# A change to a kernel

A Trainium2 kernel in raw Bass. Each change is traced through the code before it is run; then its result is given, and at the end why.

## The inputs

From the reference program:

~~~python
kernel_name = 'mk_seq_preln_d1_jaxref_r8_ea6a46'
_drawn_inputs = setup_inputs
def setup_inputs(seed: int=0):
    np.random.seed(seed)
    _w = jnp.asarray
    def _L0_attn_setup():
        import jax, jax.numpy as jnp
        import numpy as np
        NQ, NKV, HD, SW = (32, 8, 64, 64)
        QM = NQ // NKV
        def _rope_tables(L):
            inv_freq = (1.0 / 1024.0) ** jnp.linspace(0.0, 1.0, HD // 4)
            inv_freq = jnp.concatenate([inv_freq, jnp.zeros(HD // 4)])
            theta = jnp.arange(L, dtype=jnp.float32)[:, None] * inv_freq[None, :]
            return (jnp.cos(theta), jnp.sin(theta))
        def _apply_rope(x, cos, sin):
            x1, x2 = jnp.split(x, 2, axis=-1)
            return jnp.concatenate([x1 * cos + x2 * sin, -x1 * sin + x2 * cos], axis=-1)
        key = jax.random.key(seed)
        k1, k2, k3 = jax.random.split(key, 3)
        B, L, D = (1, 256, 256)
        x = jax.random.normal(k1, (B, L, D), jnp.float32)
        W_qkv = jax.random.normal(k2, (D, (NQ + 2 * NKV) * HD), jnp.float32) * 0.02
        W_out = jax.random.normal(k3, (NQ * HD, D), jnp.float32) * 0.02
        s = jnp.zeros((1, NKV, QM), jnp.float32)
        return {'x': x, 'W_qkv': W_qkv, 'W_out': W_out, 's': s}
    _L0_attn_in = _L0_attn_setup()
    def _L0_ffn_setup():
        import math
        import jax, jax.numpy as jnp
        import numpy as np
        NUM_EXPERTS = 8
        TOP_K = 2
        CAP_FACTOR = 1.25
        D_MODEL = 256
        D_HIDDEN = 1024
        B, S = (4, 256)
        key = jax.random.key(seed)
        ks = jax.random.split(key, 6)
        x = jax.random.normal(ks[0], (B, S, D_MODEL), dtype=jnp.float32)
        gating_w = jax.random.normal(ks[1], (D_MODEL, NUM_EXPERTS), dtype=jnp.float32) * (1.0 / math.sqrt(D_MODEL))
        w1 = jax.random.normal(ks[2], (NUM_EXPERTS, D_MODEL, D_HIDDEN), dtype=jnp.float32) * (1.0 / math.sqrt(D_MODEL))
        b1 = jnp.zeros((NUM_EXPERTS, D_HIDDEN), dtype=jnp.float32)
        w2 = jax.random.normal(ks[3], (NUM_EXPERTS, D_HIDDEN, D_MODEL), dtype=jnp.float32) * (1.0 / math.sqrt(D_HIDDEN))
        b2 = jnp.zeros((NUM_EXPERTS, D_MODEL), dtype=jnp.float32)
        return {'x': x, 'gating_w': gating_w, 'w1': w1, 'b1': b1, 'w2': w2, 'b2': b2}
    _L0_ffn_in = _L0_ffn_setup()
    _d = {'L0_attn_x': _L0_attn_in['x'], 'L0_attn_W_qkv': _L0_attn_in['W_qkv'], 'L0_attn_W_out': _L0_attn_in['W_out'], 'L0_attn_s': _L0_attn_in['s'], 'L0_ffn_gating_w': _L0_ffn_in['gating_w'], 'L0_ffn_w1': _L0_ffn_in['w1'], 'L0_ffn_b1': _L0_ffn_in['b1'], 'L0_ffn_w2': _L0_ffn_in['w2'], 'L0_ffn_b2': _L0_ffn_in['b2']}
    _x0 = _d['L0_attn_x']
    _d['L0_attn_x'] = jax.random.normal(jax.random.fold_in(jax.random.key(seed), 1), (4, 512, 256), dtype=_x0.dtype)
    del _x0
    return _d
def setup_inputs(seed=0):
    import zlib
    import numpy as np
    out = dict(_drawn_inputs(seed))
    spreads = {'L0_attn_s': (0.0, 0.1), 'L0_ffn_b1': (0.0, 0.1), 'L0_ffn_b2': (0.0, 0.1)}
    factors = {}
    for name, (base, spread) in spreads.items():
        noise = np.random.default_rng([zlib.crc32(name.encode()), seed]).standard_normal(out[name].shape)
        drawn = base * np.exp(spread * noise) if base else spread * noise
        out[name] = jnp.asarray(drawn.astype(out[name].dtype))
    for name, factor in factors.items():
        out[name] = (out[name] * factor).astype(out[name].dtype)
    return out
~~~

## The kernel

This version passes the check below. Parts that the changes do not touch are left out, as marked.

~~~python
from contextlib import ExitStack
import concourse.bass as bass
from concourse import mybir
from concourse.alu_op_type import AluOpType as ALU
F32 = mybir.dt.float32
F32R = mybir.dt.float32r
U32 = mybir.dt.uint32
ACT = mybir.ActivationFunctionType
AX = mybir.AxisListType.X
P = 128
B, L, D = 4, 512, 256
T = B * L
TILES = T // P
TPB = L // P
KC = D // P
NKV, QM, HD = 8, 4, 64
NQ = NKV * QM
GROUPS = B * NKV
BAND = 64
GW = QM * HD + 2 * HD
RH = HD // 4
PAIRS = QM // 2
UNITS = QM * TPB
E, HID, CAP, TOPK = 8, 1024, 640, 2
HC = HID // P
SLOTT = CAP // P
HALF = CAP // 2
EPS = 1e-5
SCALE = HD ** -0.5
MASKED = -3.0e38
NOWHERE = 1.0e6
LAG = 4
RING = 8
def moe_layer(nc, x, w_qkv, w_out, sink, gate_w, w1, b1, w2, b2, rope, out):
    ctx = ExitStack()
    with ctx:
        slot_rows = nc.dram_tensor("slot_rows", (E * CAP, D), F32, kind="Internal").ap()
        expert_rows = nc.dram_tensor("expert_rows", (E * CAP, D), F32, kind="Internal").ap()
        def sem(name):
            return ctx.enter_context(nc.semaphore(name))
        def sb(name, shape, dt=F32, c=ctx):
            return c.enter_context(nc.sbuf_tensor(name, shape, dt))
        banks = [ctx.enter_context(nc.psum_tensor(f"bank{i}", [P, 512], F32)) for i in range(8)]
        FFN2 = banks[4:8] + banks[3:4]
        SCORE, TURN = banks[0:2], banks[2:4]
        OUT, PROJ, QTURN, KTURN = banks[4], banks[5], banks[6], banks[7]
        x_sb = sb("x_sb", [P, TILES, D])
        identity = sb("identity", [P, P])
        stats = sb("stats", [P, TPB, 6])
        mean_var = sb("mean_var", [P, TPB, 2])
        var_eps = sb("var_eps", [P, TPB])
        std = sb("std", [P, TPB])
        rstd0 = sb("rstd0", [P, TPB])
        newton = sb("newton", [P, TPB])
        rstd = sb("rstd", [P, TPB])
        gate_sb = sb("gate_sb", [P, KC, E])
        xn2 = sb("xn2", [P, TPB, D])
        x2T = sb("x2T", [P, TPB * KC, P])
        before = sb("before", [P, P])
        ones = sb("ones", [P, P])
        iota8 = sb("iota8", [P, E])
        logit_max = sb("logit_max", [P, TPB])
        gates = sb("gates", [P, TPB, E])
        gate_sum = sb("gate_sum", [P, TPB])
        top_val = sb("top_val", [P, TPB, 8])
        top_idx = sb("top_idx", [P, TPB, 8], U32)
        top_e = sb("top_e", [P, TPB, TOPK])
        top_sum = sb("top_sum", [P, TPB])
        top_w = sb("top_w", [P, TPB, TOPK])
        onehot = sb("onehot", [P, TPB, TOPK, E])
        count = sb("count", [P, TPB, E])
        placed = sb("placed", [P, E])
        prefix = sb("prefix", [P, TPB, E])
        picked = sb("picked", [P, TPB, TOPK, E])
        position = sb("position", [P, TPB, TOPK])
        valid = sb("valid", [P, TPB, TOPK])
        slot_f = sb("slot_f", [P, TPB, TOPK])
        skip_f = sb("skip_f", [P, TPB, TOPK])
        scatter_idx = sb("scatter_idx", [P, TPB * TOPK], U32)
        gather_idx = sb("gather_idx", [P, TILES * TOPK], U32)
        item_w = sb("item_w", [P, TILES * TOPK])
        s_const = sem("s_const")
        s_x_in = [sem(f"s_x_in{b}") for b in range(B)]
        s_w0_in = sem("s_w0_in")
        s_wo_in = sem("s_wo_in")
        s_sink_in = sem("s_sink_in")
        s_weights_in = sem("s_weights_in")
        s_small_in = sem("s_small_in")
        s_gate_in = sem("s_gate_in")
        s_bias_in = sem("s_bias_in")
        s_rows_gone = sem("s_rows_gone")
        s_dve = sem("s_dve")
        s_pool = sem("s_pool")
        s_hi = sem("s_hi")
        s_pool2 = sem("s_pool2")
        s_ln = sem("s_ln")
        s_sink = sem("s_sink")
        s_denom = sem("s_denom")
        s_place = sem("s_place")
        s_route = sem("s_route")
        s_top = sem("s_top")
        s_first = sem("s_first")
        s_passed = sem("s_passed")
        s_var = sem("s_var")
        s_std = sem("s_std")
        s_norm = sem("s_norm")
        s_norm_turned = sem("s_norm_turned")
        s_xT = sem("s_xT")
        s_xcur = sem("s_xcur")
        s_proj = sem("s_proj")
        s_proj_out = sem("s_proj_out")
        s_v = sem("s_v")
        s_split = sem("s_split")
        s_qk_turned = sem("s_qk_turned")
        s_q_ready = sem("s_q_ready")
        s_k_ready = sem("s_k_ready")
        s_scores = sem("s_scores")
        s_neg_max = sem("s_neg_max")
        s_probs = sem("s_probs")
        s_turned = sem("s_turned")
        s_probs_t = [sem("s_probs_t_even"), sem("s_probs_t_odd")]
        s_sink_arg = sem("s_sink_arg")
        s_sink_exp = sem("s_sink_exp")
        s_recip = sem("s_recip")
        s_recip_wide = sem("s_recip_wide")
        s_recip_sb = sem("s_recip_sb")
        s_pv = sem("s_pv")
        s_heads = sem("s_heads")
        s_y = sem("s_y")
        s_residual = sem("s_residual")
        s_zero_rows = sem("s_zero_rows")
        s_norm2 = sem("s_norm2")
        s_norm2_turned = sem("s_norm2_turned")
        s_x2T = sem("s_x2T")
        s_logits = sem("s_logits")
        s_shifted = sem("s_shifted")
        s_gate_exp = sem("s_gate_exp")
        s_count = sem("s_count")
        s_prefix = sem("s_prefix")
        s_routed = sem("s_routed")
        s_scattered = sem("s_scattered")
        s_w1_in = sem("s_w1_in")
        s_w2_in = sem("s_w2_in")
        s_b1_turned = sem("s_b1_turned")
        s_b1 = sem("s_b1")
        s_w1_hi = sem("s_w1_hi")
        s_w1_lo = sem("s_w1_lo")
        s_w2_hi = sem("s_w2_hi")
        s_w2_lo = sem("s_w2_lo")
        s_slots_in = sem("s_slots_in")
        s_slots_turned = sem("s_slots_turned")
        s_slots_hi = sem("s_slots_hi")
        s_slots_lo = sem("s_slots_lo")
        s_hidden = sem("s_hidden")
        s_relu = sem("s_relu")
        s_hidden_hi = sem("s_hidden_hi")
        s_hidden_lo = sem("s_hidden_lo")
        s_expert = sem("s_expert")
        s_expert_sb = sem("s_expert_sb")
        s_expert_out = sem("s_expert_out")
        s_gathered = [sem("s_gathered0"), sem("s_gathered1")]
        s_combined = sem("s_combined")
        s_out = [sem("s_out0"), sem("s_out1")]
        actx = ExitStack()
        xT = sb("xT", [P, KC, T - L], c=actx)
        w_sb = sb("w_sb", [P, KC, NKV, GW], c=actx)
        wo_sb = sb("wo_sb", [P, NQ // 2, D], c=actx)
        xcur = sb("xcur", [P, KC, L], c=actx)
        xn = sb("xn", [P, 2, D], c=actx)
        zeros = sb("zeros", [P, D], c=actx)
        mask = sb("mask", [P, TPB, L], c=actx)
        rope_sb = sb("rope_sb", [P, TPB, 3, RH], c=actx)
        identity_r = sb("identity_r", [P, P], F32R, c=actx)
        sink_all = sb("sink_all", [P, NQ], c=actx)
        sink_cur = sb("sink_cur", [P, 2, QM], c=actx)
        sink_neg = sb("sink_neg", [P, 2, QM], c=actx)
        qk_sb = [sb(f"qk_sb{i}", [P, GW - HD], c=actx) for i in range(2)]
        v_next = sb("v_next", [P, TPB, HD], c=actx)
        rot_a = sb("rot_a", [P, (QM + 1) * 2 * RH], c=actx)
        rot_b = sb("rot_b", [P, (QM + 1) * 2 * RH], c=actx)
        qk_split = [sb(f"qk_split{i}", [P, 6 * P], F32R, c=actx) for i in range(2)]
        q_st = [sb(f"q_st{i}", [P, QM, L], F32R, c=actx) for i in range(2)]
        k_st = [sb(f"k_st{i}", [P, 2, L], F32R, c=actx) for i in range(2)]
        v_sb = [sb(f"v_sb{i}", [P, TPB, HD], c=actx) for i in range(2)]
        probs = [sb(f"probs{i}", [P, L], c=actx) for i in range(RING)]
        probs_t = [sb(f"probs_t{h}", [P, TPB, L], c=actx) for h in range(QM)]
        neg_max = [sb(f"neg_max{i}", [P, UNITS], c=actx) for i in range(2)]
        sums = [sb(f"sums{i}", [P, UNITS], c=actx) for i in range(2)]
        sink_arg = sb("sink_arg", [P, UNITS], c=actx)
        sink_exp = sb("sink_exp", [P, UNITS], c=actx)
        denom = sb("denom", [P, UNITS], c=actx)
        recip = sb("recip", [P, UNITS], c=actx)
        recip_cols = sb("recip_cols", [P, TPB, 2, HD], c=actx)
        recip_sb = [sb(f"recip_sb{p}", [P, L], c=actx) for p in range(PAIRS)]
        heads = [sb(f"heads{p}", [P, L], c=actx) for p in range(PAIRS)]
        actx.close()
        mctx = ExitStack()
        w1_raw = sb("w1_raw", [P, KC, HID], c=mctx)
        w2_raw = sb("w2_raw", [P, HC, D], c=mctx)
        b1_rows = sb("b1_rows", [E * HC, P], c=mctx)
        b1_sb = sb("b1_sb", [P, E, HC], c=mctx)
        b1_cur = sb("b1_cur", [P, HC], c=mctx)
        b2_sb = sb("b2_sb", [P, E, D], c=mctx)
        w1_hi = sb("w1_hi", [P, KC, HID], F32R, c=mctx)
        w1_lo = sb("w1_lo", [P, KC, HID], F32R, c=mctx)
        w2_hi = sb("w2_hi", [P, HC, D], F32R, c=mctx)
        w2_lo = sb("w2_lo", [P, HC, D], F32R, c=mctx)
        slots = sb("slots", [P, SLOTT, D], c=mctx)
        slots_hi = sb("slots_hi", [P, KC * CAP], F32R, c=mctx)
        slots_lo = sb("slots_lo", [P, KC * CAP], F32R, c=mctx)
        hidden = [sb(f"hidden{i}", [P, CAP], c=mctx) for i in range(2)]
        hidden_hi = sb("hidden_hi", [P, HC, CAP], F32R, c=mctx)
        hidden_lo = sb("hidden_lo", [P, HC, CAP], F32R, c=mctx)
        expert_sb = sb("expert_sb", [P, SLOTT, D], c=mctx)
        gathered = [sb(f"gathered{i}", [P, TPB * TOPK, D], c=mctx) for i in range(2)]
        combined = [sb(f"combined{i}", [P, TPB, D], c=mctx) for i in range(2)]
        mctx.close()
        AHEAD = {
            "pe": [s_pv, s_y],
            "pool": [s_rows_gone],
            "dve": [s_heads, s_residual],
        }
        def start_ahead(eng, name):
            for s in AHEAD[name]:
                eng.sem_inc(s, 1)
        def later(n):
            return not isinstance(n, int) or n > 0
        def plain(eng):
            eng.sem_inc(s_passed, 1)
        x_rows = x.rearrange("b (t p) d -> p (b t) d", p=P)
        out_rows = out.rearrange("b (t p) d -> p (b t) d", p=P)
        PROJ_AT = {-15: 0, -13: 1, -12: 2, -7: 3}
        QK_AT = {-11: 0, -8: 1, -5: 2, -2: 3}
        PV_AT = {13 + 8 * p + c: (p, c) for p in range(PAIRS) for c in range(TPB)}
        SINK_AT = {8: 0, 16: 1}
        RECIP_AT = {10: 0, 17: 1}
        WIDEN_AT = {13: 0, 19: 1}
        HEADS_AT = {17: 0, 25: 1}
        Y_AT = {26: 0, 28: 1}
        def period(step, g, j, prev=True, cur=True, nxt=True, also=None, b=None):
            for n in range(UNITS):
                if cur:
                    step(n, g, j, int(nxt), b)
                if prev:
                    step(n + UNITS, g - 1, 1 - j, int(cur) + int(nxt), None)
                if nxt:
                    step(n - UNITS, g + 1, 1 - j, 2, b)
                if also:
                    also(n)
        ROUTE_FROM = -4
        def all_periods(eng, step, route):
            def route_first(b):
                return lambda n: route(n - UNITS, b, False) if n - UNITS >= ROUTE_FROM else None
            period(step, 0, 0, prev=False)
            period(step, 1, 1)
            with eng.Fori(0, B - 1) as b:
                with eng.Fori(0, NKV // 2 - 1) as i:
                    for k in range(2):
                        period(step, b * NKV + i * 2 + (k + 2), k)
                period(step, b * NKV + NKV, 0, also=route_first(b))
                period(step, b * NKV + (NKV + 1), 1, also=lambda n: route(n, b, False), b=b)
            with eng.Fori(0, NKV // 2 - 2) as i:
                for k in range(2):
                    period(step, i * 2 + (GROUPS - NKV + 2 + k), k)
            period(step, GROUPS - 2, 0)
            period(step, GROUPS - 1, 1, nxt=False)
            period(step, GROUPS, 0, cur=False, nxt=False, also=route_first(B - 1))
            for r in range(UNITS):
                route(r, B - 1, True)
        block = ctx.enter_context(nc.Block())
        @block.sync
        def _(sp):
            sp.dma_start(x_sb[:, 0:TPB, :], x_rows[:, 0:TPB, :]).then_inc(s_x_in[0], 16)
            QW, KW = NQ * HD, NKV * HD
            parts = [(0, QM * HD, 0), (QM * HD, HD, QW), (QM * HD + HD, HD, QW + KW)]
            for at, width, col in parts:
                sp.dma_start(w_sb[:, :, 0, at:at + width],
                             w_qkv[:, col:col + width].rearrange("(c p) n -> p c n", p=P)).then_inc(s_w0_in, 16)
            sp.dma_start(rope_sb[:, :, :, :], rope).then_inc(s_small_in, 16)
            sp.wait_ge(s_w0_in, 16 * 3)
            for b in range(1, B):
                sp.dma_start(x_sb[:, b * TPB:(b + 1) * TPB, :],
                             x_rows[:, b * TPB:(b + 1) * TPB, :]).then_inc(s_x_in[b], 16)
            for kc in range(KC):
                rows = w_qkv[kc * P:(kc + 1) * P, :]
                for at, width, col in parts:
                    sp.dma_start(w_sb[:, kc, 1:NKV, at:at + width],
                                 rows[:, col + width:col + NKV * width].rearrange("p (g n) -> p g n", n=width)
                                 ).then_inc(s_weights_in, 16)
            sp.dma_start(sink_all[:, :], sink.rearrange("a k m -> a (k m)").partition_broadcast(P)
                         .rearrange("p a n -> p (a n)")).then_inc(s_sink_in, 16)
            sp.dma_start(wo_sb[:, :, :], w_out.rearrange("(c p) n -> p c n", p=P)).then_inc(s_wo_in, 16)
            sp.dma_start(gate_sb[:, :, :], gate_w.rearrange("(c p) e -> p c e", p=P)).then_inc(s_gate_in, 16)
            sp.wait_ge(s_xT, TPB)
            sp.sem_inc(s_xcur, 16)
            sp.wait_ge(s_const, 3)
            sp.dma_start(slot_rows.rearrange("(p j) d -> p j d", p=P),
                         zeros[:, :].unsqueeze(1).broadcast_to([P, E * CAP // P, D])).then_inc(s_zero_rows, 16)
            sp.wait_ge(s_xT, TILES)
            with sp.Fori(1, B) as b:
                sp.wait_ge(s_proj, b * (NKV * TPB))
                sp.dma_start(xcur[:, :, :], xT[:, :, bass.ds(b * L - L, L)]).then_inc(s_xcur, 16)
            sp.wait_ge(s_xcur, 16 * B)
            sp.wait_ge(s_proj, GROUPS * TPB)
            sp.dma_start(w1_raw[:, :, :], w1[0].rearrange("(c p) n -> p c n", p=P)).then_inc(s_w1_in, 16)
            sp.dma_start(w2_raw[:, :, :], w2[0].rearrange("(c p) n -> p c n", p=P)).then_inc(s_w2_in, 16)
            sp.wait_ge(s_residual, 2 * GROUPS + 1)
            sp.dma_start(b1_rows[:, :], b1.rearrange("e (c p) -> (e c) p", p=P)).then_inc(s_bias_in, 16)
            sp.dma_start(b2_sb[:, :, :].rearrange("p e d -> p (e d)"),
                         b2.rearrange("(a e) d -> a (e d)", a=1).partition_broadcast(P)
                         .rearrange("p a n -> p (a n)")).then_inc(s_bias_in, 16)
            sp.wait_ge(s_scattered, 16 * TILES * TOPK)
            def slots_in(e):
                sp.dma_start(slots[:, :, :], slot_rows[bass.ds(e * CAP, CAP), :]
                             .rearrange("(p j) d -> p j d", j=SLOTT)).then_inc(s_slots_in, 16)
            def rows_out(e):
                sp.wait_ge(s_expert_sb, SLOTT * e + SLOTT)
                sp.dma_start(expert_rows[bass.ds(e * CAP, CAP), :].rearrange("(p j) d -> p j d", j=SLOTT),
                             expert_sb[:, :, :]).then_inc(s_expert_out, 16)
            slots_in(0)
            with sp.Fori(0, E - 1) as e:
                sp.wait_ge(s_slots_turned, e * 3 + 3)
                slots_in(e + 1)
                sp.wait_ge(s_w1_hi, e + 1)
                sp.wait_ge(s_w1_lo, e + 1)
                sp.dma_start(w1_raw[:, :, :], w1[bass.ds(e + 1, 1)].rearrange("a (c p) n -> p (a c) n", p=P)
                             ).then_inc(s_w1_in, 16)
                sp.wait_ge(s_w2_hi, e + 1)
                sp.wait_ge(s_w2_lo, e + 1)
                sp.dma_start(w2_raw[:, :, :], w2[bass.ds(e + 1, 1)].rearrange("a (c p) n -> p (a c) n", p=P)
                             ).then_inc(s_w2_in, 16)
                rows_out(e)
            rows_out(E - 1)
            with sp.Fori(0, B // 2) as half:
                for i in range(2):
                    sp.wait_ge(s_combined, half * 2 + i + 1)
                    sp.dma_start(out_rows[:, bass.ds((half * 2 + i) * TPB, TPB), :],
                                 combined[i][:, :, :]).then_inc(s_out[i], 16)
            for i in range(2):
                sp.wait_ge(s_out[i], 16 * (B // 2))
        @block.gpsimd
        def _(pool):
            start_ahead(pool, "pool")
            steps = [0]
            def own(ins):
                steps[0] += 1
                ins.then_inc(s_pool, 1)
                pool.wait_ge(s_pool, steps[0])
            own(nc.gpsimd.memset(identity[:, :], 0.0))
            nc.gpsimd.affine_select(out=identity[:, :], in_=identity[:, :], compare_op=ALU.not_equal, fill=1.0,
                                    base=0, pattern=[[-1, P]], channel_multiplier=1).then_inc(s_const, 1)
            pool.wait_ge(s_const, 1)
            nc.gpsimd.tensor_copy(identity_r[:, :], identity[:, :]).then_inc(s_const, 1)
            nc.gpsimd.memset(zeros[:, :], 0.0)
            own(nc.gpsimd.memset(mask[:, :, :], MASKED))
            for t in range(TPB):
                own(nc.gpsimd.affine_select(out=mask[:, t, :], in_=mask[:, t, :], compare_op=ALU.is_ge, fill=0.0,
                                            base=t * P, pattern=[[-1, L]], channel_multiplier=1))
                last = nc.gpsimd.affine_select(out=mask[:, t, :], in_=mask[:, t, :], compare_op=ALU.is_ge, fill=0.0,
                                               base=BAND - 1 - t * P, pattern=[[1, L]], channel_multiplier=-1)
                if t < TPB - 1:
                    own(last)
            last.then_inc(s_const, 1)
            before_group = steps[0]
            ROT_STEPS = 4
            def split(g, t):
                q = g * TPB + t
                pool.wait_ge(s_proj_out, q + 1)
                if later(q - 1):
                    pool.wait_ge(s_qk_turned, q - 1)
                src, dst = qk_sb[t % 2], qk_split[t % 2]
                NH = QM + 1
                rot = src[:, :].rearrange("p (h j r) -> p h j r", j=2, r=HD // 2)[:, :, :, 0:RH]
                cos = rope_sb[:, t, 0, :].unsqueeze(1).unsqueeze(1)
                sin = rope_sb[:, t, 1, :].unsqueeze(1)
                nsin = rope_sb[:, t, 2, :].unsqueeze(1)
                a = rot_a[:, :].rearrange("p (h j r) -> p h j r", j=2, r=RH)
                c = rot_b[:, :].rearrange("p (h j r) -> p h j r", j=2, r=RH)
                base = before_group + q * ROT_STEPS
                nc.gpsimd.tensor_tensor(a, rot, cos.broadcast_to([P, NH, 2, RH]), ALU.mult).then_inc(s_pool, 1)
                nc.gpsimd.tensor_tensor(c[:, :, 0, :], rot[:, :, 1, :], sin.broadcast_to([P, NH, RH]),
                                        ALU.mult).then_inc(s_pool, 1)
                nc.gpsimd.tensor_tensor(c[:, :, 1, :], rot[:, :, 0, :], nsin.broadcast_to([P, NH, RH]),
                                        ALU.mult).then_inc(s_pool, 1)
                pool.wait_ge(s_pool, base + 3)
                nc.gpsimd.tensor_tensor(rot, a, c, ALU.add).then_inc(s_pool, 1)
                pool.wait_ge(s_pool, base + 4)
                plain(pool)
                q_in = src[:, 0:QM * HD].rearrange("p (h d) -> p h d", d=HD)
# ... lines 390 to 398 left out
            def keep_v(g, j):
                if later(2 * g - 2):
                    pool.wait_ge(s_pv, 2 * g - 2 + 1)
                plain(pool)
                nc.gpsimd.tensor_copy(v_sb[j][:, :, :], v_next[:, :, :]).then_inc(s_v, 1)
            pool.wait_ge(s_small_in, 16)
            def group(g, j, routed=None):
                for t in range(TPB):
                    split(g, t)
                    if routed is not None:
                        scatter(routed, t)
                keep_v(g, j)
            def scatter(b, t):
                if t == 0:
                    pool.wait_ge(s_routed, b + 1)
                plain(pool)
                for k in range(TOPK):
                    c = t * TOPK + k
                    nc.gpsimd.indirect_dma_start(
                        slot_rows, bass.IndirectOffsetOnAxis(ap=scatter_idx[:, c:c + 1], axis=0),
                        xn2[:, t, :], None, bounds_check=E * CAP - 1, oob_is_err=False).then_inc(s_scattered, 16)
# ... lines 420 to 460 left out
        def _(act):
            def norm_out(b):
                act.wait_ge(s_var, b + 1)
                nc.scalar.activation(std[:, :], var_eps[:, :], ACT.Sqrt).then_inc(s_std, 1)
                for t in range(TPB):
                    act.wait_ge(s_norm_turned, b * TPB + t + 1)
                    rows = xcur[:, :, t * P:(t + 1) * P] if b == 0 else xT[:, :, (b - 1) * L + t * P:(b - 1) * L + (t + 1) * P]
                    nc.scalar.activation(rows,
                                         SCORE[t % 2][:, 0:D].rearrange("p (c q) -> p c q", c=KC),
                                         ACT.Copy).then_inc(s_xT, 1)
            def proj_out(g, t):
                q = g * TPB + t
                act.wait_ge(s_proj, q + 1)
                if later(q - 1):
                    act.wait_ge(s_split, q - 1)
                if t == 0 and later(g):
                    act.wait_ge(s_v, g)
                nc.scalar.activation(qk_sb[t % 2][:, :], PROJ[:, 0:GW - HD], ACT.Copy)
                nc.scalar.activation(v_next[:, t, :], PROJ[:, GW - HD:GW], ACT.Copy).then_inc(s_proj_out, 1)
            def k_out(g, j, t):
                act.wait_ge(s_qk_turned, g * TPB + t + 1)
                nc.scalar.activation(k_st[j][:, :, t * P:(t + 1) * P],
                                     KTURN[:, 0:2 * P].rearrange("p (s q) -> p s q", s=2),
                                     ACT.Copy).then_inc(s_k_ready, 1)
# ... lines 485 to 541 left out
            act.wait_ge(s_b1_turned, 1)
            nc.scalar.activation(b1_sb[:, :, :], PROJ[:, 0:E * HC].rearrange("p (e c) -> p e c", e=E),
                                 ACT.Copy).then_inc(s_b1, 1)
            act.wait_ge(s_b1, 1)
            def w1_split(e):
                act.wait_ge(s_w1_in, e * 16 + 16)
                if later(e):
                    act.wait_ge(s_hidden, e * HC)
                nc.scalar.activation(w1_hi[:, :, :], w1_raw[:, :, :], ACT.Copy).then_inc(s_w1_hi, 1)
                if later(e):
                    act.wait_ge(s_relu, e * HC)
                nc.scalar.activation(b1_cur[:, :], b1_sb[:, bass.ds(e, 1), :].rearrange("p a c -> p (a c)"),
                                     ACT.Copy).then_inc(s_b1, 1)
            def w2_split(e):
                act.wait_ge(s_w2_in, e * 16 + 16)
                if later(e):
                    act.wait_ge(s_expert, e * SLOTT)
                nc.scalar.activation(w2_hi[:, :, :], w2_raw[:, :, :], ACT.Copy).then_inc(s_w2_hi, 1)
            def slots_split(e):
                for c in range(3):
                    act.wait_ge(s_slots_turned, e * 3 + (c + 1))
                    n0, n1 = c * 512, min(KC * CAP, c * 512 + 512)
                    nc.scalar.activation(slots_hi[:, n0:n1], banks[c][:, 0:n1 - n0],
                                         ACT.Copy).then_inc(s_slots_hi, 1)
            def relus(e, with_w2):
                act.wait_ge(s_b1, e + 2)
                for c in range(HC):
                    n = e * HC + c
                    act.wait_ge(s_hidden, n + 1)
                    if later(n - 1):
                        act.wait_ge(s_hidden_lo, n - 1)
                    for half in range(2):
                        ins = nc.scalar.activation(hidden[c % 2][:, half * HALF:(half + 1) * HALF],
                                                   banks[4 + 2 * (c % 2) + half][:, 0:HALF], ACT.Relu,
                                                   bias=b1_cur[:, c:c + 1])
                    ins.then_inc(s_relu, 1)
# ... lines 578 to 588 left out
        def _(dve):
# ... lines 590 to 611 left out
            def norm(b):
                dve.wait_ge(s_x_in[b], 16)
                layernorm_stats(lambda t: x_sb[:, b * TPB + t, :], b)
                for t in range(TPB):
                    if later(b * TPB + t - 1):
                        dve.wait_ge(s_norm_turned, b * TPB + t - 1)
                    nc.vector.tensor_scalar(xn[:, t % 2, :], x_sb[:, b * TPB + t, :], mean_var[:, t, 0:1],
                                            rstd[:, t:t + 1], ALU.subtract, ALU.mult).then_inc(s_norm, 1)
            def q_out(g, j, t):
                dve.wait_ge(s_qk_turned, g * TPB + t + 1)
                nc.vector.tensor_copy(q_st[j][:, :, t * P:(t + 1) * P],
                                      QTURN[:, :].rearrange("p (h q) -> p h q", h=QM)).then_inc(s_q_ready, 1)
            def sinks(g, j):
                cols = sink_all[:, bass.ds((g % NKV) * QM, QM)]
                nc.vector.tensor_copy(sink_cur[:, j, :], cols).then_inc(s_sink, 1)
                nc.vector.tensor_scalar(sink_neg[:, j, :], cols, -1.0, None, ALU.mult).then_inc(s_sink, 1)
            def dve_step(n, g, j, follow, routed):
                if n == -1:
                    sinks(g, j)
                if 0 <= n < UNITS:
                    U = g * UNITS + n
# ... lines 633 to 673 left out
                if n in HEADS_AT:
# ... lines 675 to 679 left out
                    nc.vector.tensor_tensor(heads[p][:, :], OUT[:, :], recip_sb[p][:, :], ALU.mult).then_inc(s_heads, 1)
                if n - 1 in Y_AT:
                    half = Y_AT[n - 1]
                    dve.wait_ge(s_y, 2 * g + half + 1 + 1)
                    if later(2 * g):
# ... lines 685 to 701 left out
                def step(ins, n):
                    ins.then_inc(s_route, 1)
                    dve.wait_ge(s_route, b * 12 + n)
                def ln(ins, n):
                    ins.then_inc(s_ln, 1)
                    dve.wait_ge(s_ln, (b + B) * 13 + n)
# ... lines 708 to 798 left out
            def slots_split(e):
                for c in range(3):
                    n0, n1 = c * 512, min(KC * CAP, c * 512 + 512)
                    dve.wait_ge(s_slots_hi, e * 3 + (c + 1))
                    nc.vector.tensor_tensor(slots_lo[:, n0:n1], banks[c][:, 0:n1 - n0],
                                            slots_hi[:, n0:n1].bitcast(F32), ALU.subtract).then_inc(s_slots_lo, 1)
            def hidden_split(e):
                if later(e):
                    dve.wait_ge(s_expert, e * SLOTT)
                for c in range(HC):
                    n = e * HC + c
                    dve.wait_ge(s_relu, n + 1)
                    nc.vector.tensor_copy(hidden_hi[:, c, :], hidden[c % 2][:, :]).then_inc(s_hidden_hi, 1)
                    dve.wait_ge(s_hidden_hi, n + 1)
                    nc.vector.tensor_tensor(hidden_lo[:, c, :], hidden[c % 2][:, :],
                                            hidden_hi[:, c, :].bitcast(F32), ALU.subtract).then_inc(s_hidden_lo, 1)
            def rows_out(e):
                if later(e):
                    dve.wait_ge(s_expert_out, e * 16)
                for s in range(SLOTT):
                    dve.wait_ge(s_expert, e * SLOTT + (s + 1))
                    nc.vector.tensor_tensor(expert_sb[:, s, :], FFN2[s][:, 0:D],
                                            b2_sb[:, bass.ds(e, 1), :].rearrange("p a d -> p (a d)"),
                                            ALU.add).then_inc(s_expert_sb, 1)
            slots_split(0)
            hidden_split(0)
# ... lines 825 to 850 left out
        def _(pe):
            start_ahead(pe, "pe")
            pe.wait_ge(s_const, 2)
            def turn_norm(b):
                for t in range(TPB):
                    n = b * TPB + t
                    pe.wait_ge(s_norm, n + 1)
                    if n >= 2:
                        pe.wait_ge(s_xT, n - 1)
                    for kc in range(KC):
                        ins = nc.tensor.transpose(SCORE[t % 2][:, kc * P:(kc + 1) * P],
                                                  xn[:, t % 2, kc * P:(kc + 1) * P], identity[:, :])
                    ins.then_inc(s_norm_turned, 1)
# ... lines 864 to 892 left out
                    nc.tensor.transpose(QTURN[:, h * P:(h + 1) * P].bitcast(F32R), src[:, h * P:(h + 1) * P],
                                        identity_r[:, :])
                for s in range(2):
                    ins = nc.tensor.transpose(KTURN[:, s * P:(s + 1) * P].bitcast(F32R),
                                              src[:, (QM + s) * P:(QM + s + 1) * P], identity_r[:, :])
                ins.then_inc(s_qk_turned, 1)
            def pe_step(n, g, j, follow, routed):
                if 0 <= n < UNITS:
                    h, t = divmod(n, TPB)
                    U = g * UNITS + n
                    if n == 0:
                        pe.wait_ge(s_q_ready, (g + 1) * TPB)
                        pe.wait_ge(s_k_ready, (g + 1) * TPB)
                    if later(U - 1):
                        pe.wait_ge(s_neg_max, U - 1)
                    for s in range(2):
                        ins = nc.tensor.matmul(SCORE[n % 2][:, :], q_st[j][:, h, t * P:(t + 1) * P],
                                               k_st[j][:, s, :], start=(s == 0), stop=(s == 1))
                    ins.then_inc(s_scores, 1)
                u = n - LAG
                if 0 <= u < UNITS:
                    pe.wait_ge(s_probs, g * UNITS + u + 1)
                    if later(g * (UNITS // 2) + u // 2):
                        pe.wait_ge(s_probs_t[u % 2], g * (UNITS // 2) + u // 2)
                    for c in range(TPB):
                        ins = nc.tensor.transpose(TURN[u % 2][:, c * P:(c + 1) * P],
                                                  probs[u % RING][:, c * P:(c + 1) * P], identity[:, :])
                    ins.then_inc(s_turned, 1)
                if n in PROJ_AT:
                    project(g, PROJ_AT[n], routed)
                if n in WIDEN_AT:
                    p = WIDEN_AT[n]
                    pe.wait_ge(s_recip, 2 * g + p + 1)
                    if follow:
                        pe.wait_ge(s_q_ready, (g + 1) * TPB + (3 if p == 0 else 4))
                    if later(2 * g + p):
                        pe.wait_ge(s_recip_sb, 2 * g + p)
                    for t in range(TPB):
                        ins = nc.tensor.transpose(QTURN[:, t * P:(t + 1) * P],
                                                  recip_cols[:, t, :, :].rearrange("p h d -> p (h d)"),
                                                  identity[:, :])
                    ins.then_inc(s_recip_wide, 1)
                if n in PV_AT:
                    p, c = PV_AT[n]
                    if c == 0:
                        for s in range(2):
                            pe.wait_ge(s_probs_t[s], g * (UNITS // 2) + 4 * (p + 1))
                        pe.wait_ge(s_v, g + 1)
                        if later(2 * g + p):
                            pe.wait_ge(s_heads, 2 * g + p + 1)
                        if routed is not None:
                            pe.wait_ge(s_place, routed + 2)
                    for hh in range(2):
                        ins = nc.tensor.matmul(OUT[hh * HD:(hh + 1) * HD, :], v_sb[j][:, c, :],
                                               probs_t[2 * p + hh][:, c, :], start=(c == 0), stop=(c == TPB - 1))
                    if c == TPB - 1:
                        ins.then_inc(s_pv, 1)
                if n in Y_AT:
                    half = Y_AT[n]
                    pe.wait_ge(s_heads, 2 * g + 2 + 1)
                    if half == 0 and follow == 2:
                        pe.wait_ge(s_proj_out, (g + 3) * TPB)
                    if later(2 * g + half):
                        pe.wait_ge(s_residual, 2 * g + half + 1)
                    for tt in range(2):
                        t = 2 * half + tt
                        for p in range(PAIRS):
                            ins = nc.tensor.matmul(
                                PROJ[:, tt * D:(tt + 1) * D], heads[p][:, t * P:(t + 1) * P],
                                wo_sb[:, bass.ds((g % NKV) * PAIRS + p, 1), :].rearrange("p a n -> p (a n)"),
                                start=(p == 0), stop=(p == PAIRS - 1))
                    ins.then_inc(s_y, 1)
                if n in QK_AT:
                    turn_qk(g, QK_AT[n], routed)
            turn_norm(0)
            pe.wait_ge(s_w0_in, 16 * 3)
            project(0, 0)
            project(0, 1)
            turn_norm(1)
            project(0, 2)
            turn_qk(0, 0)
            turn_norm(2)
            project(0, 3)
            turn_qk(0, 1)
            turn_norm(3)
            turn_qk(0, 2)
            turn_qk(0, 3)
            pe.wait_ge(s_weights_in, 16 * 3 * KC)
            pe.wait_ge(s_wo_in, 16)
            pe.wait_ge(s_gate_in, 16)
            pe.wait_ge(s_const, 4)
            def pe_route(r, b, last):
                if r in (3, 4):
                    half = r - 3
                    pe.wait_ge(s_norm2, b * TPB + (2 * half + 2))
                    if half == 1:
                        pe.wait_ge(s_x2T, b * 2 + 1)
                    elif not last:
                        pe.wait_ge(s_k_ready, b * (NKV * TPB) + (NKV + 2) * TPB)
                    for m in range(2 * KC):
                        t, kc = 2 * half + m // KC, m % KC
                        ins = nc.tensor.transpose(KTURN[:, m * P:(m + 1) * P], xn2[:, t, kc * P:(kc + 1) * P],
                                                  identity[:, :])
                    ins.then_inc(s_norm2_turned, 1)
                if r == 6:
                    pe.wait_ge(s_x2T, b * 2 + 2)
                    if not last:
                        pe.wait_ge(s_proj_out, b * (NKV * TPB) + ((NKV + 2) * TPB + 3))
                    for t in range(TPB):
                        for kc in range(KC):
                            ins = nc.tensor.matmul(PROJ[:, t * E:(t + 1) * E], x2T[:, t * KC + kc, :],
                                                   gate_sb[:, kc, :], start=(kc == 0), stop=(kc == KC - 1))
                    ins.then_inc(s_logits, 1)
                if r == 11:
                    pe.wait_ge(s_count, b + 1)
                    if last:
                        pe.wait_ge(s_heads, 2 * GROUPS + 1)
                    else:
                        pe.wait_ge(s_heads, b * (2 * NKV) + (2 * (NKV + 1) + 1))
                    for t in range(TPB + 1):
                        for s in range(t):
                            ins = nc.tensor.matmul(OUT[:, t * E:(t + 1) * E], ones[:, :], count[:, s, :],
                                                   start=(s == 0), stop=(s == TPB - 1))
                        if t < TPB:
                            ins = nc.tensor.matmul(OUT[:, t * E:(t + 1) * E], before[:, :], count[:, t, :],
                                                   start=(t == 0), stop=True)
                    ins.then_inc(s_prefix, 1)
            all_periods(pe, pe_step, pe_route)
            pe.wait_ge(s_bias_in, 32)
            pe.wait_ge(s_shifted, B)
            nc.tensor.transpose(PROJ[:, 0:E * HC], b1_rows[:, :], identity[0:E * HC, 0:E * HC]).then_inc(s_b1_turned, 1)
            def turn_slots(e):
                pe.wait_ge(s_slots_in, e * 16 + 16)
                if later(e):
                    pe.wait_ge(s_slots_lo, e * 3)
                    pe.wait_ge(s_hidden, e * HC)
                for m in range(KC * SLOTT):
                    kc, s = divmod(m, SLOTT)
                    ins = nc.tensor.transpose(banks[m // 4][:, (m % 4) * P:(m % 4 + 1) * P],
                                              slots[:, s, kc * P:(kc + 1) * P], identity[:, :])
                    if m % 4 == 3 or m == KC * SLOTT - 1:
                        ins.then_inc(s_slots_turned, 1)
            W1X = [(w1_hi, slots_hi), (w1_hi, slots_lo), (w1_lo, slots_hi)]
            W2X = [(hidden_hi, w2_hi), (hidden_hi, w2_lo), (hidden_lo, w2_hi)]
            def to_hidden(e):
                pe.wait_ge(s_slots_lo, e * 3 + 3)
                pe.wait_ge(s_w1_lo, e + 1)
                for c in range(HC):
                    n = e * HC + c
                    if c < 2 and later(e):
                        pe.wait_ge(s_expert_sb, e * SLOTT - (3 if c == 0 else 1))
                    if later(n - 1):
                        pe.wait_ge(s_relu, n - 1)
                    for half in range(2):
                        for kc in range(KC):
                            for m, (w, a) in enumerate(W1X):
                                at = kc * CAP + half * HALF
                                ins = nc.tensor.matmul(banks[4 + 2 * (c % 2) + half][:, 0:HALF],
                                                       w[:, kc, c * P:(c + 1) * P], a[:, at:at + HALF],
                                                       start=(kc == 0 and m == 0), stop=(kc == KC - 1 and m == 2))
                    ins.then_inc(s_hidden, 1)
            def to_rows(e):
                pe.wait_ge(s_w2_lo, e + 1)
                pe.wait_ge(s_hidden_lo, e * HC + HC)
                if later(e):
                    pe.wait_ge(s_expert_sb, e * SLOTT)
                for s in range(SLOTT):
                    for c in range(HC):
                        for m, (a, w) in enumerate(W2X):
                            ins = nc.tensor.matmul(FFN2[s][:, 0:D], a[:, c, s * P:(s + 1) * P], w[:, c, :],
                                                   start=(c == 0 and m == 0), stop=(c == HC - 1 and m == 2))
                    ins.then_inc(s_expert, 1)
            turn_slots(0)
            pe.wait_ge(s_b1, 1)
            to_hidden(0)
            turn_slots(1)
            to_rows(0)
            with pe.Fori(1, E - 1) as e:
                to_hidden(e)
                turn_slots(e + 1)
                to_rows(e)
            to_hidden(E - 1)
            to_rows(E - 1)
def rope_tables():
    import numpy as np
    freq = (np.float32(1.0 / 1024.0) ** np.linspace(0.0, 1.0, RH, dtype=np.float32)).astype(np.float32)
    theta = np.arange(L, dtype=np.float32)[:, None] * freq[None, :]
    tables = np.stack([np.cos(theta), np.sin(theta), -np.sin(theta)], axis=1).astype(np.float32)
    return np.ascontiguousarray(tables.reshape(TPB, P, 3, RH).transpose(1, 0, 2, 3))
_INS = ["L0_attn_x", "L0_attn_W_qkv", "L0_attn_W_out", "L0_attn_s", "L0_ffn_gating_w",
        "L0_ffn_w1", "L0_ffn_b1", "L0_ffn_w2", "L0_ffn_b2"]
def kernel(**inputs):
    import numpy as np
    import concourse.bacc as bacc
    from concourse.bass_utils import run_bass_kernel_spmd
    nc = bacc.Bacc("TRN2", target_bir_lowering=False, num_devices=1)
    arrays, args = {}, []
    for name in _INS:
        a = np.ascontiguousarray(inputs[name])
        arrays[f"in_{name}"] = a
        args.append(nc.dram_tensor(f"in_{name}", a.shape, F32, kind="ExternalInput").ap())
    arrays["rope"] = rope_tables()
    args.append(nc.dram_tensor("rope", arrays["rope"].shape, F32, kind="ExternalInput").ap())
    args.append(nc.dram_tensor("out", (B, L, D), F32, kind="ExternalOutput").ap())
    moe_layer(nc, *args)
    r = run_bass_kernel_spmd(nc, [arrays], core_ids=[0])
    return r.results[0]["out"]
~~~

## The check

Each version is built for the chip and then run in the instruction-level simulator with its race detector on. The run must end, and the outputs must be finite and agree with the reference within bounds. A version can fail by a data race, a semaphore race, a deadlock, NaN or inf, wrong values, a read of memory that it has not written, or a refusal by the build. The simulator fills memory that was never written with NaN and refuses most reads of bytes that still belong to an earlier tile. The race detector takes semaphore waits and drains, with what follows from them, as order. Queue order serves between TensorE's matmuls and transposes, except in the row-tile case below; on another engine it does not order a compute instruction's write after an earlier compute instruction's read, whatever the distance. It also counts as data races, when nothing orders them, two engines on one PSUM bank and 32-partition quadrant, reads included; two matmuls from different row tiles of one tiling mode into one bank and quadrant; and two Pool instructions in which different Q7 cores both read or both write the same 16 partitions, the cores being counted from each operand's start partition. A wait on an engine's compute instruction covers its earlier compute instructions. Most reads of SBUF or PSUM bytes last written under another tensor's name are refused, padding included.

## Change 1, to the kernel above

~~~diff
--- before.py
+++ after.py
@@ -236,7 +236,7 @@
         RECIP_AT = {10: 0, 17: 1}
         WIDEN_AT = {13: 0, 19: 1}
         HEADS_AT = {17: 0, 25: 1}
-        Y_AT = {26: 0, 28: 1}
+        Y_AT = {27: 0, 29: 1}
         def period(step, g, j, prev=True, cur=True, nxt=True, also=None, b=None):
             for n in range(UNITS):
                 if cur:
@@ -1053,11 +1053,12 @@
                     ins.then_inc(s_hidden, 1)
             def to_rows(e):
                 pe.wait_ge(s_w2_lo, e + 1)
-                pe.wait_ge(s_hidden_lo, e * HC + HC)
                 if later(e):
                     pe.wait_ge(s_expert_sb, e * SLOTT)
                 for s in range(SLOTT):
                     for c in range(HC):
+                        if s == 0:
+                            pe.wait_ge(s_hidden_lo, e * HC + (c + 1))
                         for m, (a, w) in enumerate(W2X):
                             ins = nc.tensor.matmul(FFN2[s][:, 0:D], a[:, c, s * P:(s + 1) * P], w[:, c, :],
                                                    start=(c == 0 and m == 0), stop=(c == HC - 1 and m == 2))
~~~

### Trace

1. The diff, hunk by hunk.
 - `Y_AT = {27: 0, 29: 1}`: PE's output matmuls into PROJ (bank 5) move one step later, and so does the DVE residual keyed by `n - 1 in Y_AT`. Semaphores: s_y, s_residual, s_heads, s_proj_out.
 - `to_rows`: the single wait `s_hidden_lo >= e*HC + HC` ahead of the loops goes.
 - `to_rows`: at s == 0 each c waits for `e*HC + (c + 1)`. This touches hidden_hi, hidden_lo and FFN2[0], which is bank 4.

2. Y_AT placement. `period` gives the previous group steps n+16, up to 31. Half 0 on PE moves from n=10 to n=11, half 1 from 12 to 13; the DVE residuals move from n=11, 13 to n=12, 14. All lie within 0..15, so none is dropped, and the counts stay at two per group.

3. Do the Y waits still find their increments? Half 0 waits `s_proj_out >= (g+3)*TPB`. Group g+2 projects at steps -15, -13, -12, -7, which are n=1, 3, 4, 9, before n=11. The s_heads wait needs DVE step 25, n=9. Half 1 at n=13 waits for residual half 0, issued by DVE at n=12 after s_y from PE n=11. No cycle shows in the printed waits. The next period's first project is at n=1, after DVE's n=14. `project` itself is partly left out.

4. Routing beside the later residual. `route_first` begins at r=-4, which is n=12. In `period` the previous group's step precedes `also(n)`, so residual half 0 is issued before route -4 and half 1 (n=14) before route -2. Which tile each dve_route step reads is left out, so nothing is decided from it. On PE, r=6 uses PROJ at n=6 and r=11 uses OUT; neither falls between the two Y halves.

5. Operands of the new waits. For s=0, c=0, e=0 the wait is s_hidden_lo >= 1. DVE writes hidden_hi[:,0], waits on it, then writes hidden_lo[:,0] and increments, so both are ready. The middle trip c=4 waits for 5, and c=7 for 8. For s=1..4 PE has already passed the wait for 8. Reads of hidden_hi and hidden_lo are ordered.

6. The removed wait also protected PSUM. `FFN2 = banks[4:8] + banks[3:4]`, so s=0 writes bank 4 columns 0:256. `to_hidden` writes `banks[4 + 2*(c % 2) + half]`: c=6 fills banks 4 and 5, c=7 fills banks 6 and 7. ACT's relu then reads columns 0:320 of them. Is relu c=6 finished when s=0, c=0 writes bank 4?

7. For e=0, to_hidden at c=7 waits `s_relu >= n - 1` = 6, which covers relus c=0..5 only. Relu c=6 raises s_relu to 7. `turn_slots(1)` follows and waits s_slots_in 32, s_slots_lo 3 and s_hidden 8; s_hidden is PE's own count, and none of these covers relu 6. `to_rows(0)` waits s_w2_lo 1, skips `later(0)`, then waits s_hidden_lo 1, which covers relu 0. The matmul with `start=True` then overwrites bank 4 while ACT may still be reading, or not yet have read, the hidden values of c=6. The waits for 7 and 8 at c=6 and c=7 come after bank 4 was already written by c=0..5.

8. Could s_w2_lo close it by transitivity? w2_split(e) on ACT needs only s_w2_in and `s_expert >= e*SLOTT`, not a relu. Its calls, and the w2_lo producer, are in left-out lines. `relus(e, with_w2)` suggests a call placed among the relus for some experts, which could cover some c, but no printed line places one after relu 6. For e>=1, `s_expert_sb >= e*SLOTT` names the previous expert's rows and does not help.

9. Later banks: s=1 writes bank 5 after s=0's last wait, for count 8, which implies all eight relus. Banks 6, 7 and 3 follow as well. Bank 3 is not among turn_slots' banks 0..2. Only bank 4 at s=0 is exposed.

10. The kind of failure. PE writes and ACT reads the same bytes of bank 4 in all quadrants with no order; the Trainium skill's PSUM page also makes two engines in one bank and quadrant a collision. Wrong hidden values for channels 768..895 may follow, but the unordered pair is reported by the detector first. No wait was found that could hang: PE's waits for 1..8 are all met by DVE work depending on matmuls already issued.

11. Weighing. The Y shift appears to hold on the printed lines, with a small residual chance of trouble in dve_route. The bank 4 overwrite against relu c=6 is unordered on every printed path and would recur per expert unless the unseen w2 split covers it. The forecast is a data race.

Verdict before the run: it fails with a data race (chance of passing: 6 in 100).

### Result

The version failed with a data race.

~~~text
PsumBankConflict: PSUM bank conflict (core 0): PE WRITE(bank4) and the earlier Activation READ(bank4) both use PSUM bank 4, partitions 0-31, and nothing orders them: the earlier instruction is Activation instruction #1336 and engine PE is only synchronized with Activation instructions through #1335.
Prior Instruction I-2663 : ACT Activation wait:S[s_hidden_lo]>=5 out=[dt.float32@hidden0_set:[[640, 128], [1, 320]]] in=[dt.float32@bank4_set:[[512, 128], [1, 320]], dt.float32@b1_cur_set+6:[[8, 128], [1, 1]], 1, 0] func=ActivationFunctionType.Relu 
Current Instruction I-8933 :  PE Matmult wait:S[s_hidden_lo]>=1 out=[dt.float32@bank4_set:[[512, 128], [1, 256]]] in=[dt.float32r@w2_hi_set:[[2048, 128], [1, 256]], dt.float32r@hidden_hi_set:[[5120, 128], [1, 128]]] start_tensor_calc=True stop_tensor_calc=False tile_size=(128, 128) tile_position=(0, 0) 
~~~

## Trying a fix

Steps 6 and 7 found this fault. The Activation read of bank4 with b1_cur+6 and wait s_hidden_lo>=5 is relu c=6; the PE write waiting s_hidden_lo>=1 is s=0, c=0. A repair must make that write wait for s_relu 7.

~~~diff
--- before.py
+++ after.py
@@ -1054,4 +1054,5 @@
             def to_rows(e):
                 pe.wait_ge(s_w2_lo, e + 1)
+                pe.wait_ge(s_relu, e * HC + (HC - 1))
                 if later(e):
                     pe.wait_ge(s_expert_sb, e * SLOTT)
~~~

Relu c=6 raises s_relu to e * HC + 7 after both halves, so its read of bank 4 ends before the first row matmul. Bank 5 and later follow the wait for count 8. Relu 6 needs only s_hidden already raised and s_hidden_lo e * HC + 5 from DVE, so no cycle appears. The Y_AT shift came before the reported instruction in program order; wrong values through unseen routing lines remain a small risk. Chance of passing: 92 in 100.

The patched version passed the check.

The simulator run confirms the order on bank 4; no chip ran this version. The patch cures the fault.

"must make that write wait for s_relu 7" is too strong: with bank 3 first in `FFN2` and `to_hidden`'s `s_expert_sb` waits moved to match, s=0 would avoid bank 4. "needs only" omits `act.wait_ge(s_b1, e + 2)` and queue order. Some calls queued on ACT are in left-out lines, so that the added wait causes no deadlock is shown by the run, not by the printed lines alone. Relu c=6 implies s_hidden_lo 5, so only the waits for 6, 7 and 8 can still hold PE.

## Why change 1 failed

The rule that decides the case is that two engines may not use one PSUM bank and 32-partition quadrant without order. It is in the check's description and in the Trainium skill's page "PSUM — Partial Sum Buffer".

Before the change, `s_hidden_lo >= e*HC + HC` implied all eight relus, since DVE waits s_relu n + 1 before it writes chunk n. It thus protected bank 4 as well as the operands.

A chip does not arbitrate: an overlap raises PSUM_COLLISION with wrong reads, and a late relu reads overwritten sums. How often that happens was not run.

The trace in hindsight. The forecast was right, by the real cause; steps 6 and 7 decided it.

Step 4 is false where it says "neither falls between the two Y halves": outside the final routing, r=11 is issued at n=11 after Y half 0 and before half 1 at n=13. It writes OUT (bank 4) while Y writes PROJ (bank 5), so nothing breaks there.

Step 8 rested on left-out `w2_split` calls; the message settles that s_w2_lo did not cover relu 6 for e=0. Steps 3 and 4 left a doubt about `project` and the routing under the shifted Y_AT; the patched version keeps that shift and passes in the simulator.

To carry over. When one wait for a full count is split into per-chunk waits, check which other accesses the full count also ordered, PSUM banks included. No write that a smaller count now lets start may reach a PSUM bank and quadrant whose earlier use by another engine is covered only by a later chunk's wait.
